# A change to a kernel

A Trainium2 kernel in raw Bass. Each change is traced through the code before it is run; then its result is given, and at the end why.

## The inputs

From the reference program:

~~~python
kernel_name = 'mk_decoder_postln_d1_seqx_r4_b4a2d5'
~~~

The reference program's inputs, by name, type and shape:

~~~text
x: float32 [32, 112, 256]
ctx_1024: float32 [32, 375, 256]
mask_Bx1xSxS2_bk1: bool [32, 1, 112, 375]
L0_attn_W: float32 [256, 256]
L0_xattn_Wq: float32 [256, 256]
L0_xattn_bq: float32 [256]
L0_xattn_Wk: float32 [256, 256]
L0_xattn_bk: float32 [256]
L0_xattn_Wv: float32 [256, 256]
L0_xattn_bv: float32 [256]
L0_xattn_Wo: float32 [256, 256]
L0_xattn_bo: float32 [256]
L0_ffn_Wr: float32 [256, 8]
L0_ffn_Wi: float32 [8, 256, 256]
L0_ffn_Wo: float32 [8, 256, 256]
~~~

## The kernel

This version passes the check below. Parts that the changes do not touch are left out, as marked.

~~~python
from contextlib import ExitStack
import concourse.bass as bass
from concourse import mybir
fp32, f32r, u8, u32 = mybir.dt.float32, mybir.dt.float32r, mybir.dt.uint8, mybir.dt.uint32
ALU = mybir.AluOpType
ACT = mybir.ActivationFunctionType
AX = mybir.AxisListType
BATCH, TOK, DIM, KEYS = 32, 112, 256, 375
HEADS, HEAD_DIM, EXPERTS = 16, 16, 8
KT = 3
KP = KEYS // KT
KEYS_EVEN = KEYS + KEYS % 2
# ... lines 13 to 26 left out
SPAN = TOK // STEP + 1
TILES = BATCH * TOK // ROWS
RING_TILES = 4
TILE_BUFFERS = 3
LAST_MIX = (TILES - 1, "m2")
PRODUCT_PLACE = (0, 1, 2, 3, 4, 5, 6, 7)
TILE_STEPS = ("lg", "m0", "m1", "m2", "m3")
THRESH = 0.01
NEPS = 1e-5
# ... lines 36 to 46 stand in the diff
STEPS = ("Sc", "self_max", "self_nmax", "self_exp", "rsum", "self_p", "sparse", "vacuum", "PT",
         "sparseT", "att", "sparse_den", "vac_scaled", "sparse_r", "x_cas", "y1", "stats1", "mom1",
         "var1", "rstd1", "x1", "ctx_hi", "ctx_lo", "x1T", "ax1T", "qT", "q0",
         "q1", "q_hi0", "q_lo0", "q_hi1", "q_lo1", "K0", "k_hi0", "k_lo0", "K1",
         "k_hi1", "k_lo1", "V0", "v0", "V1", "v1", "V2", "v2", "mask",
         "mx0", "nmaxT0", "mx1", "nmaxT1", "o_sb", "oT", "rden", "o_norm", "aT",
         "attnT", "attn_lo", "Wo", "y2", "stats2", "mom2", "var2", "rstd2", "x2",
         "x2T", "x2_hi", "x2_lo", "lg", "cross", "gate_max", "gate_exp", "gate_r", "gate_p",
         "top_p", "top_i", "top_f", "gate_a", "gate_b", "gate", "m0", "m1", "m2",
         "m3", "stats3", "mom3", "var3", "rstd3", "out")
# ... lines 57 to 77 left out
    it = b - ahead
# ... lines 79 to 81 left out
        before = it + n // len(USES) + ahead
# ... lines 83 to 85 left out
def decoder_layer(nc, x, x_T, context_T, mask, attn_w_T, wq, bq, wk, bk, wv, bv, wo, bo, wr, wi_T, wout,
                  consts, q_scratch, out):
    ctx = ExitStack()
    with ctx:
# ... lines 90 to 124 left out
        sparse_p = sb("sparse", [TOK, TOK])
        vacuum_p = sb("vacuum", [TOK, TOK])
        sparse_sum = sb("sparse_sum", [TOK, 1])
        sparse_denom = sb("sparse_den", [TOK, 1])
        sparse_recip = sb("sparse_r", [TOK, 1])
        vac_sum = sb("vac_sum", [TOK, 1])
        vac_scale = sb("vac_scaled", [TOK, 1])
        x_casimir = sb("x_cas", [TOK, DIM])
        sparse_T = sb("sparseT", [TOK, TOK])
        y1_sb = sb("y1", [TOK, DIM])
        x1 = [sb(f"x1_{k}", [TOK, DIM]) for k in range(2)]
        x1_plus = [sb(f"x1_bo{k}", [TOK, DIM]) for k in range(3)]
        x1T = sb("x1T", [128, DC, TOK])
# ... lines 138 to 243 left out
        def _(sp):
            def load_x(b):
                if b >= 2:
                    sp.wait_ge(done["att"], b - 1)
                if b >= 2:
                    sp.wait_ge(done["x_cas"], b - 1)
                sp.dma_start(xT[b % 2][:, :, :], x_T[b]).then_inc(x_in[b % 2], 16)
                sp.dma_start(x_sb[b % 2][:, :], x[b]).then_inc(x_in[b % 2], 16)
            def load_context(b):
                if b >= 2:
                    sp.wait_ge(done["ctx_lo"], b - 1)
                sp.dma_start(ctx_sb[b % 2][:, :, :], context_T[b]).then_inc(ctx_in[b % 2], 16)
            def load_mask(b):
                sp.dma_start(mask_u8[b % MASKS][:, :], mask[b]).then_inc(mask_in[b % MASKS], 16)
# ... lines 258 to 276 left out
            def high_queries_out(b):
                sp.wait_ge(done["q_hi0"], b + 1)
                sp.wait_ge(done["q_hi1"], b + 1)
                sp.dma_start(q_scratch[b % 2][0], q_hi[:, :, :, :].rearrange("p h c q -> p (h c q)").bitcast(fp32))\
                  .then_inc(q_hi_out[b % 2], 16)
            def low_queries_out(b):
                sp.wait_ge(done["q_lo0"], b + 1)
                sp.wait_ge(done["q_lo1"], b + 1)
                sp.dma_start(q_scratch[b % 2][1], q_lo[:, :, :, :].rearrange("p h c q -> p (h c q)").bitcast(fp32))\
                  .then_inc(q_lo_out[b % 2], 16)
            def stack_queries(b, third):
# ... lines 288 to 297 left out
            def stack_keys(b, n):
                if n == 0:
                    sp.wait_ge(done["k_lo0"], b + 1)
                    sp.wait_ge(done["k_lo1"], b + 1)
                if n == 1:
                    sp.wait_ge(done["k_lo1"], b + 1)
                if n == 2:
                    sp.wait_ge(done["k_lo1"], b + 1)
# ... lines 306 to 308 left out
            def neg_max_to_stack(b, c):
                if c == 0:
                    sp.wait_ge(done["nmaxT0"], b + 1)
                if c == 1:
                    sp.wait_ge(done["nmaxT1"], b + 1)
                sp.dma_start(q_stack[b % STACKS][96:97, :, :, c, :].rearrange("o p h q -> o (p h) q").bitcast(fp32),
                             nmaxT[c][:, :].bitcast(fp32)).then_inc(neg_max_in[b % STACKS][c], 16)
            def expert_weights(e):
# ... lines 317 to 328 left out
            load_x(0)
# ... lines 330 to 333 left out
            load_context(0)
            rows(wv_sb, wv, wv_in)
            rows(wq_sb, wq)
            columns(bq_col, bq)
            columns(bk_col, bk)
            columns(bv_col, bv)
            load_mask(0)
            rows(wo_sb, wo)
            rows(wr_sb, wr)
            sp.dma_start(bo_row[:, :], bo.rearrange("(a n) -> a n", a=1).broadcast_to([TOK, DIM]))\
              .then_inc(weights_in, 16)
# ... lines 345 to 356 stand in the diff
            neg_max_to_stack(1, 1); expert_weights(7); load_x(5); load_context(4); stack_keys(3, 0)
            high_queries_out(3); load_mask(3); neg_max_to_stack(2, 0); low_queries_out(3); stack_keys(3, 2)
            stack_queries(3, 0); stack_queries(3, 1); stack_queries(3, 2); stack_keys(3, 1); stack_keys(3, 3)
            neg_max_to_stack(2, 1); move_tail(0); load_x(6); load_context(5); move_head(1)
            high_queries_out(4); load_mask(4); neg_max_to_stack(3, 0); low_queries_out(4); stack_keys(4, 0)
            stack_queries(4, 0); stack_queries(4, 1); stack_queries(4, 2); load_mask(5); stack_keys(4, 1)
            stack_keys(4, 2); stack_keys(4, 3); neg_max_to_stack(3, 1)
            for it in range(FIRST_WHOLE, LAST_WHOLE + 1):
                if it == -2:
                    expert_weights(3)
                if it == 1:
                    expert_weights(7)
                if it == 0:
                    expert_weights(6)
                if it == -5:
                    expert_weights(0)
                if it + 3 > 1:
                    at(it + 3, load_mask)
# ... lines 375 to 412 left out
        def _(pool):
            nc.gpsimd.memset(minus_half[:, :], -0.5).then_inc(setup_pool, 1)
            pool.wait_ge(setup_pool, 1)
            def fill_ones(k):
                nc.gpsimd.memset(k_stack[k][96:97, :, :, :].bitcast(fp32), 1.0).then_inc(pool_filled, 1)
                pool.wait_ge(pool_filled, k + 1)
            def var1(b):
                pool.wait_ge(done["mom1"], b + 1)
                nc.gpsimd.tensor_scalar(var_eps[0][:, :], moments[0][:, 1:2], NEPS, None, ALU.add)\
                  .then_inc(done["var1"], 1)
            def rstd1(b):
                pool.wait_ge(done["var1"], b + 1)
                nc.gpsimd.tensor_tensor(rstd[0][:, :], var_eps[0][:, :], minus_half[0:TOK, :], ALU.pow)\
                  .then_inc(done["rstd1"], 1)
# ... lines 427 to 447 left out
            def mask(b):
                pool.wait_ge(mask_in[b % MASKS], turn(b, 1, MASKS))
                if b >= 2:
                    pool.wait_ge(max_ready, HEADS * (b - 1))
                nc.gpsimd.tensor_scalar(mask_add[b % 2][:, :], mask_u8[b % MASKS][0:TOK, 0:KEYS], BIG, None, ALU.mult)\
                  .then_inc(done["mask"], 1)
            def low_context(b):
                pool.wait_ge(done["ctx_hi"], b + 1)
                for c in range(DC):
                    for keys in (slice(0, 188), slice(188, KEYS_EVEN)):
                        part = nc.gpsimd.tensor_tensor(
# ... lines 459 to 465 stand in the diff
            for it in range(FIRST_WHOLE, LAST_WHOLE + 1):
                at(it + 1, var1)
                at(it + 1, rstd1)
                at(it - 2, var2)
                at(it - 2, rstd2)
                at_tile(it - 3, var3)
                at_tile(it - 3, rstd3)
                at(it + 2, low_context)
                at(it + 1, mask)
                at(it + 1, x1_bo)
            var1(29); rstd1(29); var2(26); rstd2(26); var3(21); rstd3(21); var1(30); rstd1(30); mask(29)
            low_context(30); var2(27); rstd2(27); x1_bo(29); mask(30); var3(22); rstd3(22); x1_bo(30)
            low_context(31); var1(31); rstd1(31); mask(31); var2(28); rstd2(28); var3(23); rstd3(23)
# ... lines 479 to 481 left out
        def _(act):
# ... lines 483 to 505 left out
            def nmaxT0(b):
                act.wait_ge(done["mx0"], b + 1)
                nc.scalar.activation(nmaxT[0][:, :], bank_of["mx0"][0:CHUNK_HEADS, 0:TOK],
                                     ACT.Copy, scale=-1.0).then_inc(done["nmaxT0"], 1)
            def nmaxT1(b):
                act.wait_ge(done["mx1"], b + 1)
                nc.scalar.activation(nmaxT[1][:, :], bank_of["mx1"][0:CHUNK_HEADS, 0:TOK],
                                     ACT.Copy, scale=-1.0).then_inc(done["nmaxT1"], 1)
            def ax1T(b):
                act.wait_ge(done["x1T"], b + 1)
                nc.scalar.activation(
                    x1T[:, :, :].rearrange("p c t -> p (c t)"), bank_of["x1T"][:, 0:DC * TOK], ACT.Copy)\
                      .then_inc(done["ax1T"], 1)
            def q0(b):
                if b == 0:
                    act.wait_ge(weights_in, 16 * WEIGHTS)
                act.wait_ge(done["qT"], b + 1)
                nc.scalar.activation(q_sb[:, 0, :], bank_of["qT"][:, 0 * TOK:1 * TOK], ACT.Identity,
                                     bias=bq_col[:, 0:1]).then_inc(done["q0"], 1)
            def q_hi0(b):
                act.wait_ge(done["q1"], b + 1)
                nc.scalar.activation(q_hi[:, 0, :, :], q_sb[:, :, :], ACT.Copy, scale=head_masks[:, 0:1])\
                  .then_inc(done["q_hi0"], 1)
            def k_hi0(b):
                act.wait_ge(done["K0"], b + 1)
# ... lines 531 to 536 left out
                nc.scalar.activation(k_hi[:, 0, 0:KEYS], bank_of["K0"][:, 0:KEYS], ACT.Identity, bias=bk_col[:, 0:1])\
                  .then_inc(done["k_hi0"], 1)
            def q1(b):
                if b == 0:
                    act.wait_ge(weights_in, 16 * WEIGHTS)
                act.wait_ge(done["q0"], b + 1)
                nc.scalar.activation(q_sb[:, 1, :], bank_of["qT"][:, 1 * TOK:2 * TOK], ACT.Identity,
                                     bias=bq_col[:, 1:2]).then_inc(done["q1"], 1)
            def q_hi1(b):
                act.wait_ge(done["q1"], b + 1)
                nc.scalar.activation(q_hi[:, 1, :, :], q_sb[:, :, :], ACT.Copy, scale=head_masks[:, 1:2])\
                  .then_inc(done["q_hi1"], 1)
            def k_hi1(b):
                act.wait_ge(done["K1"], b + 1)
# ... lines 551 to 558 left out
                nc.scalar.activation(k_hi[:, 1, 0:KEYS], bank_of["K1"][:, 0:KEYS], ACT.Identity, bias=bk_col[:, 1:2])\
                  .then_inc(done["k_hi1"], 1)
            def v0(b):
                act.wait_ge(done["V0"], b + 1)
                if b == STACKS - 1:
                    act.wait_ge(products_done, PRODUCT_PLACE[1] + 1)
                nc.scalar.activation(
                    v_sb[b % STACKS][0:KP, 0, :, 0:HEAD_DIM],
                    bank_of["V0"][0:KP, 0:DIM].rearrange("p (h d) -> p h d", d=HEAD_DIM), ACT.Copy)\
                      .then_inc(done["v0"], 1)
            def v1(b):
                act.wait_ge(done["V1"], b + 1)
                if b == STACKS - 1:
                    act.wait_ge(products_done, PRODUCT_PLACE[1] + 1)
                nc.scalar.activation(
                    v_sb[b % STACKS][0:KP, 1, :, 0:HEAD_DIM],
                    bank_of["V1"][0:KP, 0:DIM].rearrange("p (h d) -> p h d", d=HEAD_DIM), ACT.Copy)\
                      .then_inc(done["v1"], 1)
            def v2(b):
                act.wait_ge(done["V2"], b + 1)
                if b == STACKS - 1:
                    act.wait_ge(products_done, PRODUCT_PLACE[1] + 1)
                nc.scalar.activation(
                    v_sb[b % STACKS][0:KP, 2, :, 0:HEAD_DIM],
                    bank_of["V2"][0:KP, 0:DIM].rearrange("p (h d) -> p h d", d=HEAD_DIM), ACT.Copy)\
                      .then_inc(done["v2"], 1)
# ... lines 585 to 590 left out
            def self_exponent(b):
                act.wait_ge(done["self_nmax"], b + 1)
                nc.scalar.activation(
                    self_exp[:, :], bank_of["Sc"][0:TOK, 0:TOK], ACT.Exp, bias=self_neg_max[:, :],
                    scale=SELF_SCALE, accum_out=self_sum[:, :]).then_inc(done["self_exp"], 1)
            def sparseT(b):
                act.wait_ge(done["PT"], b + 1)
                nc.scalar.activation(sparse_T[:, :], bank_of["PT"][0:TOK, 0:TOK], ACT.Copy).then_inc(done["sparseT"], 1)
            def high_context(b):
                act.wait_ge(ctx_in[b % 2], turn(b, 1, 2))
                if b >= 2:
                    act.wait_ge(done["V2"], b - 1)
                nc.scalar.activation(
                    ctx_hi[b % 2][:, :, :].rearrange("p c t -> p (c t)"),
                    ctx_sb[b % 2][:, :, :].rearrange("p c t -> p (c t)"), ACT.Copy).then_inc(done["ctx_hi"], 1)
# ... lines 606 to 608 left out
            def attnT(b):
                act.wait_ge(done["aT"], b + 1)
                nc.scalar.activation(attn_hi[:, :], bank_of["aT"][:, 0:DC * TOK], ACT.Copy).then_inc(done["attnT"], 1)
            def x2_hi(b):
                act.wait_ge(done["x2T"], b + 1)
                for lo, hi, place_in_ring in ring_parts(b):
                    op = nc.scalar.activation(
                        x2_high[:, :, place_in_ring:place_in_ring + hi - lo],
                        bank_of["x2T"][:, 0:DC * TOK].rearrange("p (c t) -> p c t", c=DC)[:, :, lo:hi], ACT.Copy)
                op.then_inc(done["x2_hi"], 1)
            def gate_exp(t):
                act.wait_ge(done["gate_max"], t + 1)
                nc.scalar.activation(
                    gate_e[:, :], neg_logits[:, :], ACT.Exp, bias=gate_nmax[:, :],
                    scale=-1.0, accum_out=gate_sum[:, :]).then_inc(done["gate_exp"], 1)
            def high_expert(e):
                act.wait_ge(products_done, PRODUCT_PLACE[e] + 1)
                nc.scalar.activation(
# ... lines 627 to 637 stand in the diff
            nmaxT0(1); exponent(0, 9); lay_mask(0, 11); exponent(0, 10); lay_mask(1, 0); exponent(0, 11)
            high_context(3); lay_mask(1, 1); v2(1); o_sb(0); exponent(1, 0); self_exponent(4); lay_mask(1, 2)
            v0(2); exponent(1, 1); v1(2); exponent(1, 2); attnT(0); lay_mask(1, 3); lay_mask(1, 4); nmaxT1(1)
            ax1T(3); exponent(1, 3); exponent(1, 4); lay_mask(1, 5); lay_mask(1, 6); k_hi1(3); q0(3)
            exponent(1, 5); q1(3); lay_mask(1, 7); k_hi0(3); q_hi1(3); sparseT(4); exponent(1, 6)
            exponent(1, 7); lay_mask(1, 8); lay_mask(1, 9); x2_hi(0); q_hi0(3); exponent(1, 8); nmaxT0(2)
            exponent(1, 9); lay_mask(1, 10); lay_mask(1, 11); v2(2); exponent(1, 10); exponent(1, 11)
            lay_mask(2, 0); lay_mask(2, 1); high_context(4); o_sb(1); v1(3); self_exponent(5)
            for it in range(FIRST_WHOLE, LAST_WHOLE + 1):
                at(it - 1, exponent, 0)
                before_last(it - 1, lay_mask, 2)
                if it == -1:
                    high_expert(0)
                if it == -1:
                    high_expert(1)
                at(it, v0)
# ... lines 654 to 735 left out
        def _(dve):
# ... lines 737 to 762 left out
            def split_output():
                nc.vector.tensor_copy(wo_hi[:, :, :], wo_sb[:, :, :]).then_inc(split_done, 1)
                dve.wait_ge(split_done, 6)
                nc.vector.tensor_tensor(wo_lo[:, :, :], wo_sb[:, :, :], wo_hi[:, :, :].bitcast(fp32), ALU.subtract)\
                  .then_inc(split_done, 1)
            def output_bias():
                dve.wait_ge(setup_pe, 3)
                nc.vector.tensor_tensor(bo_row[:, :], psum[0:TOK, S_BANKS[0], 0:DIM], bo_row[:, :], ALU.add)\
                  .then_inc(setup_dve, 1)
            def split_router():
# ... lines 773 to 778 left out
            def low_expert(e):
# ... lines 780 to 785 left out
            def head(b, n):
                dve.wait_ge(scores_ready, HEADS * b + n + 1)
                if n == 0:
                    dve.wait_ge(done["mask"], b + 1)
# ... lines 790 to 795 left out
            def self_max(b):
                dve.wait_ge(done["Sc"], b + 1)
                nc.vector.tensor_reduce(self_top[:, :], bank_of["Sc"][0:TOK, 0:TOK], AX.X, ALU.max, negate=True)\
                  .then_inc(done["self_max"], 1)
            def self_nmax(b):
                dve.wait_ge(done["self_max"], b + 1)
                nc.vector.tensor_scalar(self_neg_max[:, :], self_top[:, :], SELF_SCALE, None, ALU.mult)\
                  .then_inc(done["self_nmax"], 1)
            def rsum(b):
                dve.wait_ge(done["self_exp"], b + 1)
                nc.vector.reciprocal(self_rsum[:, :], self_sum[:, :]).then_inc(done["rsum"], 1)
            def self_p(b):
                dve.wait_ge(done["rsum"], b + 1)
                nc.vector.tensor_scalar(self_probs[:, :], self_exp[:, :], self_rsum[:, :], None, ALU.mult)\
                  .then_inc(done["self_p"], 1)
            def sparse(b):
                dve.wait_ge(done["self_p"], b + 1)
                nc.vector.scalar_tensor_tensor(
                    out=sparse_p[:, :], in0=self_probs[:, :], scalar=THRESH, in1=self_probs[:, :],
                    op0=ALU.is_ge, op1=ALU.mult, accum_out=sparse_sum[:, :]).then_inc(done["sparse"], 1)
            def vacuum(b):
                dve.wait_ge(done["self_p"], b + 1)
                nc.vector.scalar_tensor_tensor(
                    out=vacuum_p[:, :], in0=self_probs[:, :], scalar=THRESH, in1=self_probs[:, :],
                    op0=ALU.is_lt, op1=ALU.mult, accum_out=vac_sum[:, :]).then_inc(done["vacuum"], 1)
            def sparse_den(b):
                dve.wait_ge(done["sparse"], b + 1)
                nc.vector.tensor_scalar(sparse_denom[:, :], sparse_sum[:, :], 1e-9, None, ALU.add)\
                  .then_inc(done["sparse_den"], 1)
            def vac_scaled(b):
                dve.wait_ge(done["vacuum"], b + 1)
                nc.vector.tensor_scalar(vac_scale[:, :], vac_sum[:, :], 0.01, None, ALU.mult)\
                  .then_inc(done["vac_scaled"], 1)
            def sparse_r(b):
                dve.wait_ge(done["sparse_den"], b + 1)
                nc.vector.reciprocal(sparse_recip[:, :], sparse_denom[:, :]).then_inc(done["sparse_r"], 1)
            def x_cas(b):
                dve.wait_ge(done["vac_scaled"], b + 1)
                nc.vector.scalar_tensor_tensor(
                    out=x_casimir[:, :], in0=w_sum[:, :], scalar=vac_scale[:, :], in1=x_sb[b % 2][:, :],
                    op0=ALU.mult, op1=ALU.add).then_inc(done["x_cas"], 1)
            def y1(b):
                dve.wait_ge(done["att"], b + 1)
                dve.wait_ge(done["x_cas"], b + 1)
                dve.wait_ge(done["sparse_r"], b + 1)
                nc.vector.scalar_tensor_tensor(
                    out=y1_sb[:, :], in0=bank_of["att"][0:TOK, 0:DIM], scalar=sparse_recip[:, :],
                    in1=x_casimir[:, :], op0=ALU.mult, op1=ALU.add).then_inc(done["y1"], 1)
            def stats1(b):
                dve.wait_ge(done["y1"], b + 1)
                nc.vector.bn_stats(stats[0][:, :], y1_sb[:, :]).then_inc(done["stats1"], 1)
            def mom1(b):
                dve.wait_ge(done["stats1"], b + 1)
                nc.vector.bn_aggr(moments[0][:, :], stats[0][:, :]).then_inc(done["mom1"], 1)
# ... lines 850 to 857 left out
                nc.vector.tensor_tensor(attn_lo[:, :], bank_of["aT"][:, 0:DC * TOK], attn_hi[:, :].bitcast(fp32),
                                        ALU.subtract).then_inc(done["attn_lo"], 1)
# ... lines 860 to 874 left out
            def normalize_x1(b):
                dve.wait_ge(done["rstd1"], b + 1)
                nc.vector.tensor_scalar(x1[b % 2][:, :], y1_sb[:, :], moments[0][:, 0:1], rstd[0][:, :],
                                        ALU.subtract, ALU.mult).then_inc(done["x1"], 1)
# ... lines 879 to 888 left out
            def q_lo0(b):
                dve.wait_ge(done["q_hi0"], b + 1)
                nc.vector.scalar_tensor_tensor(
                    out=q_lo[:, 0, :, :], in0=q_sb[:, :, :], scalar=head_masks[:, 0:1],
                    in1=q_hi[:, 0, :, :].bitcast(fp32), op0=ALU.mult, op1=ALU.subtract).then_inc(done["q_lo0"], 1)
            def k_lo0(b):
                dve.wait_ge(done["k_hi0"], b + 1)
                nc.vector.scalar_tensor_tensor(
                    out=k_lo[:, 0, 0:KEYS], in0=bank_of["K0"][:, 0:KEYS], scalar=bk_col[:, 0:1],
                    in1=k_hi[:, 0, 0:KEYS].bitcast(fp32), op0=ALU.add, op1=ALU.subtract).then_inc(done["k_lo0"], 1)
            def q_lo1(b):
                dve.wait_ge(done["q_hi1"], b + 1)
                nc.vector.scalar_tensor_tensor(
                    out=q_lo[:, 1, :, :], in0=q_sb[:, :, :], scalar=head_masks[:, 1:2],
                    in1=q_hi[:, 1, :, :].bitcast(fp32), op0=ALU.mult, op1=ALU.subtract).then_inc(done["q_lo1"], 1)
            def k_lo1(b):
                dve.wait_ge(done["k_hi1"], b + 1)
                nc.vector.scalar_tensor_tensor(
                    out=k_lo[:, 1, 0:KEYS], in0=bank_of["K1"][:, 0:KEYS], scalar=bk_col[:, 1:2],
                    in1=k_hi[:, 1, 0:KEYS].bitcast(fp32), op0=ALU.add, op1=ALU.subtract).then_inc(done["k_lo1"], 1)
# ... lines 909 to 917 left out
            def y2(b):
                dve.wait_ge(done["Wo"], b + 1)
                nc.vector.tensor_tensor(y2_sb[:, :], bank_of["Wo"][0:TOK, 0:DIM], x1_plus[b % 3][:, :], ALU.add)\
# ... lines 921 to 976 left out
                    dve.wait_ge(head_in[t % TILE_BUFFERS], turn(t, 1, TILE_BUFFERS))
                    dve.wait_ge(tail_in[t % TILE_BUFFERS], turn(t, 1, TILE_BUFFERS))
                    if t > 0:
                        dve.wait_ge(done["out"], t)
                nc.vector.scalar_tensor_tensor(
                    out=mix[:, :], in0=mix_bank(t, f"m{e // 2}")[0:ROWS, (e % 2) * DIM:(e % 2 + 1) * DIM],
                    scalar=gates[t % 2][:, e:e + 1], in1=mix[:, :] if e else x2_tile[t % TILE_BUFFERS][:, :],
                    op0=ALU.mult, op1=ALU.add).then_inc(mixed, 1)
# ... lines 985 to 998 stand in the diff
            stats1(3); head(1, 12); head(1, 13); mom1(3); rsum(4); rden(0); o_norm(0); normalize_x1(3)
            head(1, 14); head(1, 15); self_p(4); attn_rest(0); sparse(4); head(2, 0); head(2, 1); y2(0)
            vacuum(4); stats2(0); head(2, 2); mom2(0); head(2, 3); k_lo1(3); vac_scaled(4); head(2, 4)
            head(2, 5); k_lo0(3); normalize_x2(0); sparse_den(4); x_cas(4); sparse_r(4); head(2, 6)
            head(2, 7); x2_lo(0); head(2, 8); y1(4); head(2, 9); q_lo0(3); q_lo1(3); head(2, 10); stats1(4)
            self_max(5); self_nmax(5); head(2, 11); head(2, 12); rsum(5); head(2, 13); mom1(4); rden(1)
            o_norm(1); self_p(5); head(2, 14); vacuum(5); sparse(5); head(2, 15); attn_rest(1)
            normalize_x1(4); vac_scaled(5); low_expert(7); y2(1); stats2(1); mom2(1)
            for it in range(FIRST_WHOLE, LAST_WHOLE + 1):
                at(it, head, 0)
                at_last(it - 1, lay_last, 7)
                if it == 1:
                    low_expert(5)
# ... lines 1012 to 1014 left out
                at(it + 2, x_cas)
# ... lines 1016 to 1152 left out
        def _(pe):
            pe.wait_ge(consts_in, 16)
            def sum_attn_w():
# ... lines 1156 to 1161 left out
            def open_blocks():
                for bank in ST_BANKS:
                    for j in range(4):
                        mm = nc.tensor.matmul(psum[:, bank, j * TOK:(j + 1) * TOK], ident, ident[:, 0:TOK],
                                              start=(j == 0), stop=True, skip_group_check=True)
                mm.then_inc(setup_pe, 1)
            def sum_values_bias():
# ... lines 1169 to 1186 left out
            def scores(b, n):
# ... lines 1188 to 1196 left out
                if n == 1 and b > 0:
                    pe.wait_ge(done["nmaxT1"], b)
# ... lines 1199 to 1235 left out
            def Sc(b):
# ... lines 1237 to 1239 left out
                    mm = nc.tensor.matmul(bank_of["Sc"][0:TOK, 0:TOK], xT[b % 2][:, c, :], xT[b % 2][:, c, :],
                                          start=(c == 0), stop=(c == DC - 1))
                mm.then_inc(done["Sc"], 1)
            def PT(b):
                pe.wait_ge(done["sparse"], b + 1)
                free("PT", b)
                nc.tensor.transpose(bank_of["PT"][0:TOK, 0:TOK], sparse_p[:, :], ident[0:TOK, 0:TOK]).then_inc(done["PT"], 1)
            def att(b):
                free("att", b)
                nc.tensor.matmul(bank_of["att"][0:TOK, 0:DIM], sparse_T[:, :], x_sb[b % 2][:, :],
                                 start=True, stop=True).then_inc(done["att"], 1)
            def x1T_(b):
# ... lines 1252 to 1254 left out
                    mm = nc.tensor.transpose(bank_of["x1T"][:, c * TOK:(c + 1) * TOK],
                                             x1[b % 2][:, c * 128:(c + 1) * 128], ident[0:TOK, 0:TOK])
                mm.then_inc(done["x1T"], 1)
            def x2T_(b):
# ... lines 1259 to 1261 left out
                    mm = nc.tensor.transpose(bank_of["x2T"][:, c * TOK:(c + 1) * TOK],
                                             x2[b % 2][:, c * 128:(c + 1) * 128], ident[0:TOK, 0:TOK])
                mm.then_inc(done["x2T"], 1)
            def qT(b):
# ... lines 1266 to 1270 left out
                        mm = nc.tensor.matmul(bank_of["qT"][:, r * TOK:(r + 1) * TOK],
                                              wq_sb[:, c, r * 128:(r + 1) * 128], x1T[:, c, :],
                                              start=(c == 0), stop=(c == DC - 1))
                mm.then_inc(done["qT"], 1)
            def K0(b):
# ... lines 1276 to 1282 left out
                    mm = nc.tensor.matmul(bank_of["K0"][:, 0:KEYS_EVEN], w_part[:, c, 0 * 128:1 * 128],
                                          x_part[:, c, :], start=(n == 0), stop=(n == 3 * DC - 1))
                mm.then_inc(done["K0"], 1)
            def K1(b):
# ... lines 1287 to 1293 left out
                    mm = nc.tensor.matmul(bank_of["K1"][:, 0:KEYS_EVEN], w_part[:, c, 1 * 128:2 * 128],
                                          x_part[:, c, :], start=(n == 0), stop=(n == 3 * DC - 1))
                mm.then_inc(done["K1"], 1)
            def V0(b):
# ... lines 1298 to 1303 left out
                    mm = nc.tensor.matmul(bank_of["V0"][0:KP, 0:DIM], x_part[:, c, 0 * KP:1 * KP],
                                          w_part[:, c, :], start=(n == 0), stop=(n == 3 * DC - 1))
                mm.then_inc(done["V0"], 1)
            def V1(b):
# ... lines 1308 to 1313 left out
                    mm = nc.tensor.matmul(bank_of["V1"][0:KP, 0:DIM], x_part[:, c, 1 * KP:2 * KP],
                                          w_part[:, c, :], start=(n == 0), stop=(n == 3 * DC - 1))
                mm.then_inc(done["V1"], 1)
            def V2(b):
# ... lines 1318 to 1323 left out
                    mm = nc.tensor.matmul(bank_of["V2"][0:KP, 0:DIM], x_part[:, c, 2 * KP:3 * KP],
                                          w_part[:, c, :], start=(n == 0), stop=(n == 3 * DC - 1))
                mm.then_inc(done["V2"], 1)
            def mx0(b):
                pe.wait_ge(max_ready, HEADS * b + 8)
                free("mx0", b)
                nc.tensor.transpose(bank_of["mx0"][0:CHUNK_HEADS, 0:TOK], nmax[:, 0:CHUNK_HEADS], ident[0:TOK, 0:TOK])\
                  .then_inc(done["mx0"], 1)
            def mx1(b):
                pe.wait_ge(max_ready, HEADS * (b + 1))
                nc.tensor.transpose(bank_of["mx1"][0:CHUNK_HEADS, 0:TOK], nmax[:, CHUNK_HEADS:HEADS], ident[0:TOK, 0:TOK])\
                  .then_inc(done["mx1"], 1)
# ... lines 1336 to 1340 left out
            def aT(b):
# ... lines 1342 to 1348 left out
                mm.then_inc(done["aT"], 1)
            def Wo(b):
# ... lines 1351 to 1355 left out
                    mm = nc.tensor.matmul(bank_of["Wo"][0:TOK, 0:DIM], attn[:, c * TOK:(c + 1) * TOK],
                                          w_part[:, c, :], start=(n == 0), stop=(n == 3 * DC - 1))
                mm.then_inc(done["Wo"], 1)
            def expert_product(e):
# ... lines 1360 to 1402 left out
            def m0(t):
                if t == 0:
                    pe.wait_ge(we_lo_done, EXPERTS)
                mix_experts(t, "m0")
            def m1(t):
                if t == 0:
                    pe.wait_ge(we_lo_done, EXPERTS)
                mix_experts(t, "m1")
            def m2(t):
                if t == 0:
                    pe.wait_ge(we_lo_done, EXPERTS)
                mix_experts(t, "m2")
            def m3(t):
# ... lines 1416 to 1428 stand in the diff
            scores(1, 8); score_block(0, 9); scores(1, 9); score_block(0, 10); att(3); scores(1, 10); Sc(4)
            score_block(0, 11); V2(1); scores(1, 11); scores(1, 12); weigh_values(0, 1); score_block(1, 0)
            scores(1, 13); score_block(1, 1); V0(2); oT(0); V1(2); score_block(1, 2); scores(1, 14)
            scores(1, 15); aT(0); K1(3); mx1(1); x1T_(3); scores(2, 0); score_block(1, 3); score_block(1, 4)
            scores(2, 1); Wo(0); qT(3); scores(2, 2); scores(2, 3); score_block(1, 5); K0(3); scores(2, 4)
            PT(4); scores(2, 5); score_block(1, 6); score_block(1, 7); weigh_values(1, 0); scores(2, 6)
            scores(2, 7); x2T_(0); att(4); score_block(1, 8); scores(2, 8); mx0(2); score_block(1, 9)
            scores(2, 9); Sc(5); scores(2, 10); V2(2); scores(2, 11); score_block(1, 10); score_block(1, 11)
            V1(3); scores(2, 12); weigh_values(1, 1); scores(2, 13); V0(3); score_block(2, 0)
            score_block(2, 1); oT(1); scores(2, 14); expert_product(7); scores(2, 15); aT(1)
            score_block(2, 2); score_block(2, 3); mx1(2); Wo(1); scores(3, 0); x1T_(4); score_block(2, 4)
            scores(3, 1); score_block(2, 5); K0(4); scores(3, 2); K1(4); scores(3, 3); score_block(2, 6)
            for it in range(FIRST_WHOLE, LAST_WHOLE + 1):
                at(it, scores, 4)
                at(it + 1, qT)
# ... lines 1444 to 1450 stand in the diff
                at(it, scores, 6)
                at(it - 1, score_block, 8)
                at(it, scores, 7)
                at(it - 2, x2T_)
                at(it + 2, PT)
                at(it - 1, weigh_values, 0)
                at(it, mx0)
                at(it, scores, 8)
# ... lines 1459 to 1461 left out
                at(it + 2, att)
                at(it - 1, score_block, 10)
                at(it, V2)
                at(it, scores, 10)
                at(it - 1, score_block, 11)
                at(it + 1, V1)
                at(it, scores, 11)
                at(it + 3, Sc)
                if it == -3:
                    open_blocks()
                if it == -3:
# ... lines 1473 to 1486 stand in the diff
                at(it, score_block, 1)
                at_tile(it - 2, m0)
                if it == 2:
                    expert_product(7)
                at(it, score_block, 2)
                at(it, scores, 15)
                at(it - 1, aT)
                at_tile(it - 2, m1)
                at(it, score_block, 3)
                at(it, mx1)
                if it == 0:
# ... lines 1498 to 1504 stand in the diff
                at(it, score_block, 4)
                at(it + 1, scores, 1)
                at(it, score_block, 5)
                at(it + 2, K0)
                if it == -2:
                    sum_values_bias()
                at(it + 1, scores, 2)
                at(it + 2, K1)
                at(it + 1, scores, 3)
                at(it, score_block, 6)
            scores(28, 4); score_block(27, 7); qT(29); scores(28, 5); scores(28, 6); m3(21); scores(28, 7)
            score_block(27, 8); score_block(27, 9); PT(30); x2T_(26); weigh_values(27, 0); mx0(28)
            scores(28, 8); att(30); score_block(27, 10); lg(22); scores(28, 9); V2(28); score_block(27, 11)
            Sc(31); scores(28, 10); scores(28, 11); weigh_values(27, 1); V0(29); scores(28, 12); oT(27)
            scores(28, 13); score_block(28, 0); score_block(28, 1); V1(29); aT(27); m0(22); scores(28, 14)
            scores(28, 15); Wo(27); m1(22); score_block(28, 2); score_block(28, 3); scores(29, 0); mx1(28)
            K0(30); scores(29, 1); scores(29, 2); m2(22); x1T_(30); score_block(28, 4); score_block(28, 5)
# ... lines 1522 to 1586 left out
~~~

## The check

Each version is built for the chip and then run in the instruction-level simulator with its race detector on. The run must end, and the outputs must be finite and agree with the reference within bounds. A version can fail by a data race, a semaphore race, a deadlock, NaN or inf, wrong values, a read of memory that it has not written, or a refusal by the build. The simulator fills memory that was never written with NaN and refuses most reads of bytes that still belong to an earlier tile.

## Change 1, to the kernel above

~~~diff
--- before.py
+++ after.py
@@ -36,11 +36,11 @@
 SELF_SCALE = DIM ** -0.5
 Q_SCALE = HEAD_DIM ** -0.5
 S_BANKS, ST_BANKS, O_BANK, G_BANKS = (0, 1), (2, 3), 4, (5, 6, 7)
-USES = [("qT", 1, "G0"), ("m3", -3, "G2"), ("E2", 1, "G1"), ("E6", -1, "G1"), ("x2T", -2, "G1"),
+USES = [("qT", 1, "G0"), ("m3", -3, "G2"), ("E2", 0, "G1"), ("E6", -1, "G1"), ("x2T", -2, "G1"),
         ("PT", 2, "G0"), ("mx0", 0, "G2"), ("lg", -2, "G1"), ("att", 2, "G0"), ("V2", 0, "G2"),
-        ("V1", 1, "G0"), ("Sc", 3, "G1"), ("E3", 1, "G0"), ("E0", 2, "G2"), ("V0", 1, "G2"),
-        ("E4", 1, "G1"), ("m0", -2, "G1"), ("E7", -2, "G1"), ("aT", -1, "G2"), ("m1", -2, "G0"),
-        ("E5", 0, "G1"), ("Wo", -1, "G2"), ("m2", -2, "G1"), ("E1", 2, "G1"), ("x1T", 2, "G0"),
+        ("E3", 0, "G0"), ("V1", 1, "G0"), ("Sc", 3, "G1"), ("E0", 1, "G2"), ("V0", 1, "G2"),
+        ("E4", 0, "G1"), ("m0", -2, "G1"), ("E7", -2, "G1"), ("aT", -1, "G2"), ("m1", -2, "G0"),
+        ("E5", 0, "G1"), ("Wo", -1, "G2"), ("m2", -2, "G1"), ("E1", 1, "G1"), ("x1T", 2, "G0"),
         ("K0", 2, "G2"), ("K1", 2, "G1")]
 RELEASED = {"qT": "q1", "x2T": "x2_lo", "PT": "sparseT", "mx0": "nmaxT0", "lg": "gate_max", "att": "y1", "V2": "v2", "V1": "v1", "Sc": "self_exp", "V0": "v0", "aT": "attn_lo", "Wo": "y2", "x1T": "ax1T", "K0": "k_lo0", "K1": "k_lo1"}
 FIRST_WHOLE, LAST_WHOLE = 3, BATCH - 5
@@ -345,12 +345,12 @@
             load_x(1)
             load_context(1)
             load_mask(1)
-            load_x(2); expert_weights(0); expert_weights(1); expert_weights(2); expert_weights(3)
-            load_mask(2); expert_weights(4); high_queries_out(0); low_queries_out(0); stack_queries(0, 0)
-            expert_weights(5); stack_queries(0, 1); stack_queries(0, 2); load_context(2); stack_keys(0, 0)
-            stack_keys(0, 1); stack_keys(0, 2); stack_keys(0, 3); load_x(3); stack_keys(1, 0)
-            stack_keys(1, 3); high_queries_out(1); neg_max_to_stack(0, 0); low_queries_out(1)
-            stack_keys(1, 2); stack_queries(1, 1); stack_queries(1, 0); stack_queries(1, 2); stack_keys(1, 1)
+            load_x(2); expert_weights(0); expert_weights(1); load_mask(2); high_queries_out(0); low_queries_out(0)
+            stack_queries(0, 0); stack_queries(0, 1); stack_queries(0, 2); stack_keys(0, 0); stack_keys(0, 1)
+            stack_keys(0, 2); stack_keys(0, 3); expert_weights(2); expert_weights(3); expert_weights(4)
+            load_context(2); load_x(3); stack_keys(1, 0); high_queries_out(1); neg_max_to_stack(0, 0)
+            low_queries_out(1); expert_weights(5); stack_keys(1, 3); stack_queries(1, 1); stack_queries(1, 0)
+            stack_keys(1, 2); stack_queries(1, 2); stack_keys(1, 1)
             load_context(3); expert_weights(6); neg_max_to_stack(0, 1); load_x(4); high_queries_out(2)
             low_queries_out(2); stack_keys(2, 0); stack_queries(2, 0); neg_max_to_stack(1, 0)
             stack_keys(2, 2); stack_queries(2, 2); stack_queries(2, 1); stack_keys(2, 1); stack_keys(2, 3)
@@ -459,7 +459,7 @@
                             ctx_lo[b % 2][:, c, keys], ctx_sb[b % 2][:, c, keys],
                             ctx_hi[b % 2][:, c, keys].bitcast(fp32), ALU.subtract)
                 part.then_inc(done["ctx_lo"], 1)
-            fill_ones(0); fill_ones(1); var1(0); rstd1(0); low_context(0); low_context(1); var1(1); rstd1(1); mask(0)
+            fill_ones(0); fill_ones(1); var1(0); rstd1(0); low_context(0); low_context(1); mask(0); var1(1); rstd1(1)
             mask(1); low_context(2); var1(2); x1_bo(0); x1_bo(1); rstd1(2)
             mask(2); low_context(3); var1(3); rstd1(3); var2(0); x1_bo(2); rstd2(0); x1_bo(3); mask(3)
             low_context(4)
@@ -627,11 +627,11 @@
                     we_hi[:, :, e * DIM:(e + 1) * DIM],
                     bank_of[f"E{e}"].rearrange("p (c n) -> p c n", c=DC), ACT.Copy).then_inc(we_hi_done, 1)
             last_fill_of_ones(); self_exponent(0); sparseT(0); high_context(0); ax1T(0); high_context(1); q0(0); q1(0); q_hi1(0)
-            q_hi0(0); self_exponent(1); high_expert(0); high_expert(1); k_hi0(0); sparseT(1); k_hi1(0); v0(0)
-            high_expert(2); v1(0); self_exponent(2); high_expert(3); high_expert(4); ax1T(1); k_hi0(1)
-            k_hi1(1); q0(1); q1(1); q_hi1(1); q_hi0(1); sparseT(2); nmaxT0(0); lay_mask(0, 0)
-            self_exponent(3); v2(0); high_context(2); high_expert(5); lay_mask(0, 1); v0(1); exponent(0, 0)
-            exponent(0, 1); lay_mask(0, 2); lay_mask(0, 3); v1(1); exponent(0, 2); exponent(0, 3); nmaxT1(0)
+            q_hi0(0); self_exponent(1); k_hi0(0); k_hi1(0); sparseT(1); high_expert(0); v0(0); v1(0)
+            self_exponent(2); ax1T(1); high_expert(1); q0(1); q1(1); q_hi1(1); q_hi0(1); k_hi0(1)
+            sparseT(2); k_hi1(1); high_expert(2); self_exponent(3); high_expert(3); nmaxT0(0); high_expert(4)
+            lay_mask(0, 0); v2(0); high_context(2); lay_mask(0, 1); v0(1); exponent(0, 0)
+            exponent(0, 1); lay_mask(0, 2); lay_mask(0, 3); v1(1); high_expert(5); exponent(0, 2); exponent(0, 3); nmaxT1(0)
             lay_mask(0, 4); lay_mask(0, 5); ax1T(2); exponent(0, 4); k_hi1(2); exponent(0, 5); lay_mask(0, 6)
             q0(2); q1(2); q_hi0(2); q_hi1(2); k_hi0(2); exponent(0, 6); sparseT(3); lay_mask(0, 7)
             lay_mask(0, 8); high_expert(6); exponent(0, 7); exponent(0, 8); lay_mask(0, 9); lay_mask(0, 10)
@@ -985,14 +985,15 @@
             self_max(0); self_nmax(0); rsum(0); self_p(0); vacuum(0); sparse(0); sparse_den(0); vac_scaled(0)
             sparse_r(0); column_sums(); x_cas(0); y1(0); stats1(0); mom1(0); split_keys(); normalize_x1(0)
             split_values(); self_max(1); self_nmax(1); q_lo1(0); q_lo0(0); rsum(1); self_p(1); sparse(1)
-            vacuum(1); split_output(); vac_scaled(1); low_expert(0); low_expert(1); sparse_den(1); x_cas(1)
-            output_bias(); split_router(); k_lo0(0); k_lo1(0); sparse_r(1); y1(1); low_expert(2); self_max(2)
-            stats1(1); mom1(1); self_nmax(2); rsum(2); low_expert(3); normalize_x1(1); head(0, 0)
-            low_expert(4); head(0, 1); self_p(2); head(0, 2); sparse(2); vacuum(2); k_lo0(1); k_lo1(1)
-            head(0, 3); head(0, 4); sparse_den(2); head(0, 5); head(0, 6); vac_scaled(2); head(0, 7)
-            head(0, 8); self_max(3); sparse_r(2); self_nmax(3); q_lo1(1); q_lo0(1); rsum(3); self_p(3)
-            vacuum(3); x_cas(2); head(0, 9); head(0, 10); y1(2); stats1(2); head(0, 11); low_expert(5)
-            vac_scaled(3); mom1(2); head(0, 12); head(0, 13); head(0, 14); sparse(3); head(0, 15)
+            k_lo0(0); k_lo1(0); vacuum(1); vac_scaled(1); sparse_den(1); x_cas(1); output_bias()
+            split_router(); sparse_r(1); y1(1); stats1(1); mom1(1); low_expert(0); split_output()
+            self_max(2); self_nmax(2); normalize_x1(1); rsum(2); low_expert(1); head(0, 0); head(0, 1)
+            self_p(2); sparse(2); head(0, 2); q_lo1(1); q_lo0(1); k_lo0(1); vacuum(2); head(0, 3)
+            head(0, 4); k_lo1(1); head(0, 5); sparse_den(2); head(0, 6); vac_scaled(2); low_expert(2)
+            head(0, 7); self_max(3); sparse_r(2); self_nmax(3); x_cas(2); head(0, 8); y1(2); rsum(3); self_p(3)
+            vacuum(3); head(0, 9); low_expert(3); head(0, 10); stats1(2); low_expert(4)
+            head(0, 11); vac_scaled(3); mom1(2); head(0, 12); head(0, 13); head(0, 14); sparse(3); head(0, 15)
+            low_expert(5)
             normalize_x1(2); head(1, 0); head(1, 1); k_lo1(2); head(1, 2); head(1, 3); q_lo0(2); q_lo1(2)
             k_lo0(2); head(1, 4); head(1, 5); head(1, 6); head(1, 7); low_expert(6); sparse_den(3); head(1, 8)
             head(1, 9); head(1, 10); x_cas(3); self_max(4); self_nmax(4); sparse_r(3); y1(3); head(1, 11)
@@ -1416,13 +1417,14 @@
                 if t == 0:
                     pe.wait_ge(we_lo_done, EXPERTS)
                 mix_experts(t, "m3")
-            Sc(0); sum_attn_w(); PT(0); att(0); open_blocks(); x1T_(0); Sc(1); qT(0); expert_product(0)
-            expert_product(1); PT(1); K0(0); sum_values_bias(); K1(0); V0(0); att(1); expert_product(2); V1(0)
-            Sc(2); expert_product(3); expert_product(4); scores(0, 0); scores(0, 1); K0(1); scores(0, 2)
-            x1T_(1); K1(1); qT(1); scores(0, 3); scores(0, 4); scores(0, 5); scores(0, 6); PT(2); Sc(3)
-            scores(0, 7); scores(0, 8); att(2); scores(0, 9); mx0(0); V2(0); scores(0, 10); expert_product(5)
-            V0(1); scores(0, 11); scores(0, 12); score_block(0, 0); score_block(0, 1); scores(0, 13); V1(1)
-            scores(0, 14); scores(0, 15); score_block(0, 2); score_block(0, 3); mx1(0); K1(2); x1T_(2)
+            Sc(0); sum_attn_w(); PT(0); att(0); open_blocks(); x1T_(0); Sc(1); qT(0); K0(0); K1(0)
+            sum_values_bias(); PT(1); expert_product(0); att(1); V0(0); V1(0); Sc(2); x1T_(1)
+            expert_product(1); scores(0, 0); scores(0, 1); qT(1); scores(0, 2); K0(1); PT(2); scores(0, 3)
+            scores(0, 4); K1(1); scores(0, 5); scores(0, 6); expert_product(2); scores(0, 7); Sc(3)
+            scores(0, 8); att(2); scores(0, 9); expert_product(3); mx0(0); expert_product(4); scores(0, 10)
+            V2(0); scores(0, 11); V0(1); scores(0, 12); score_block(0, 0); score_block(0, 1); scores(0, 13)
+            V1(1); scores(0, 14); scores(0, 15); expert_product(5); score_block(0, 2); score_block(0, 3)
+            mx1(0); K1(2); x1T_(2)
             score_block(0, 4); scores(1, 0); score_block(0, 5); scores(1, 1); qT(2); scores(1, 2)
             scores(1, 3); K0(2); PT(3); scores(1, 4); score_block(0, 6); scores(1, 5); expert_product(6)
             scores(1, 6); score_block(0, 7); score_block(0, 8); scores(1, 7); weigh_values(0, 0); mx0(1)
@@ -1444,7 +1446,7 @@
                 at(it, scores, 5)
                 at_tile(it - 3, m3)
                 at(it - 1, score_block, 7)
-                if it == -1:
+                if it == 0:
                     expert_product(2)
                 if it == 1:
                     expert_product(6)
@@ -1473,14 +1475,14 @@
                     sum_attn_w()
                 at(it - 1, weigh_values, 1)
                 at(it, scores, 12)
+                if it == 0:
+                    expert_product(3)
                 if it == -1:
-                    expert_product(3)
-                if it == -2:
                     expert_product(0)
                 at(it, score_block, 0)
                 at(it, scores, 13)
                 at(it + 1, V0)
-                if it == -1:
+                if it == 0:
                     expert_product(4)
                 at(it - 1, oT)
                 at(it, scores, 14)
@@ -1498,7 +1500,7 @@
                     expert_product(5)
                 at(it - 1, Wo)
                 at_tile(it - 2, m2)
-                if it == -2:
+                if it == -1:
                     expert_product(1)
                 at(it + 2, x1T_)
                 at(it + 1, scores, 0)
~~~

### Trace

1. Hunks in order.
   - USES: E2 1→0, E3 1→0 and moved ahead of V1 in G0, E0 2→1, E4 1→0, E1 2→1. This touches the three G banks and every `free`.
   - SP prologue: `expert_weights(2..5)` move after the stack loads of item 0, and the item 1 stack loads are permuted.
   - Pool: `mask(0)` goes before `var1(1)`.
   - ACT: high experts come later, `k_hi0(0)`, `k_hi1(0)` and the q steps of item 1 earlier.
   - DVE: `k_lo0(0)`, `k_lo1(0)` earlier, low experts later, and `split_output()` is now behind `output_bias(); split_router()`.
   - PE prologue: products later.
   - Whole loop: the `if it ==` values of products 0 to 4 change.

2. Do the new `if it ==` values agree with USES? E2, E3, E4 have ahead 0 and `it == 0`. E0 and E1 have ahead 1 and `it == -1`. E5 stays at 0. Each gives index 0. The loop starts at `FIRST_WHOLE` = 3, so these branches do not run there. Consistent.

3. Does PE order match USES order per bank?
   - G0 by USES: PT0 att0 x1T0 | qT0 PT1 att1 V1(0) x1T1 | qT1 PT2 att2 E3 V1(1) x1T2. The PE prologue issues exactly this.
   - G1: Sc0 | Sc1 K1(0) | Sc2 E1 K1(1) | E2 Sc3 E4 E5 K1(2) | E6. PE: the same.
   - G2: K0(0) | E0 V0(0) K0(1) | mx0(0) V2(0) V0(1) K0(2). PE: the same.

   No bank use is out of turn.

4. Does `att` still get its wait for sparse_T? It has only `free("att", b)`, and its predecessor in G0 is still PT(b), released by `sparseT`. Kept.

5. Releases around the moved products.
   - E1 needs self_exp of item 2. ACT has `self_exponent(2)` before `high_expert(1)`.
   - E2 needs `k_lo1(1)`, on DVE between heads 4 and 5 of item 0. PE issues K1(1) before scores 5, and ACT reaches `k_hi1(1)` after `sparseT(2)`, whose PT(2) is earlier on PE. It advances.
   - E3 needs `y1(2)`, which DVE issues after head 8. att(2) follows scores(0,8) on PE. It advances.
   - E4 needs self_exp of item 3, whose `self_nmax(3)` follows head 7.
   - E5 needs the release of E4; `low_expert(4)` is behind head 10.

   No cycle shows among printed lines. Products run 0 to 7, as `PRODUCT_PLACE` says.

6. Single buffers of the self path. self_exp is rewritten by `self_exponent(3)` after `self_nmax(3)`, which follows `rsum(2)` and `self_p(2)` on DVE. `vacuum(3)` writes vac_sum after `vac_scaled(2)` has read it. `vac_scaled(3)` comes after `x_cas(2)`, and `y1(2)` after `normalize_x1(1)`. The sparse_p rewrite of item b waits through self_exp(b), which ACT issues after `sparseT(b-1)`, hence after PT(b-1). All hold.

7. q_sb, q_hi, q_lo of item 1. qT(1) follows x1T_(1), which needs `normalize_x1(1)`, behind `q_lo1(0); q_lo0(0)` on DVE. PE also passes scores(0,0) before qT(1). The lines of `scores` that wait for the stacks are left out, so the ordering with the DMA out of q_hi rests on them. The relation is the same kind as before, with one score less in front.

8. SP. `stack_keys(1, 0)` still leads the other parts of item 1, and it waits both k_lo0 and k_lo1. `load_x(3)` sits behind `expert_weights(4)`; Sc(3) needs it, and E2 precedes Sc(3) on PE. The waits in `expert_weights` are left out. If number 4 needs no product later than 2, this advances. `neg_max_to_stack(0, 0)` precedes `expert_weights(5)`, but mx0(0) precedes product 5 on PE. Fine.

9. Pool. `mask(0)` waits mask_in, loaded early by `load_mask(0)`. No wait on a later step. Closed.

10. `split_output()` against `split_router()`. The printed body of the first is: copy to wo_hi with `.then_inc(split_done, 1)`, then `dve.wait_ge(split_done, 6)`, then the subtraction that reads wo_hi, incrementing again. The constant is absolute, not a parameter, so it encodes a place in the program. In the old order wo_hi's copy is the increment that makes 6, so five increments precede it and the subtraction makes 7. Old `split_router` came next. Its lines 773 to 778 are left out, but it stands in the same family and has room for a copy, a wait and a subtraction. In the old order its copy would make 8 and its wait would name 8.

11. The new order by hand: after the key and value splits split_done is 5, and no split stands between them and the router. If the router uses this semaphore, its copy makes 6 and a wait for 8 stands. The increments that could lift it, from wo_hi and wo_lo, sit later on the same in-order DVE queue. VectorE is a strict FIFO, as the Trainium skill's VectorE queue description in "TensorE: Matmul & The Clock Gate" says, so nothing passes the wait. DVE stops before `sparse_r(1)`.

12. The other reading: the router's wait is low enough to pass. Then split_done is already 7 before wo_hi's copy, and `wait_ge(split_done, 6)` no longer covers it. The subtraction would read wo_hi on the same engine with no effective wait, which the Trainium skill's VectorE page ("VectorE: DVE Perf Modes") says is not safe. Only a router on another semaphore escapes both.

13. Other readers of split_done. K0, V0 and Wo on PE have their waits left out. A threshold of 7 for Wo would then be met by other increments as well. That is secondary.

14. Weighing: the bank schedule, product order and buffer reuse agree in print. The unadjusted absolute count 6, with the two splits swapped, is the fault met first. The expected form is a DVE wait for a count that only later DVE instructions provide, so every engine stalls in the prologue. The remaining doubt is that the router's lines are unseen. Forecast: deadlock, with a race on wo_hi as the lesser possibility.

Verdict before the run: it deadlocks (chance of passing: 22 in 100).

### Result

The version passed the check.

## Why change 1 passed

A near version deadlocked:

~~~text
DeadlockException: Deadlock detected!
simulate(): machine quiescent with 36 timeline(s) still parked — deadlock:
  core 0 I-130: parked on SemWait { wait: SyncWait { sync_type: semaphore, id: 212, ant_name: Some("nmaxT0_done"), wait_mode: sem_ge_imm, wait_value: Some(1), wait_reg: None }, receive_overhead_ns: 0 }
  core 0 I-1500: parked on SemWait { wait: SyncWait { sync_type: semaphore, id: 187, ant_name: Some("ctx_hi_done"), wait_mode: sem_ge_imm, wait_value: Some(3), wait_reg: None }, receive_overhead_ns: 35 }
[cut]
~~~

From that version to this one:

~~~diff
--- before.py
+++ after.py
@@ -991,6 +991,6 @@
             self_p(2); sparse(2); head(0, 2); q_lo1(1); q_lo0(1); k_lo0(1); vacuum(2); head(0, 3)
             head(0, 4); k_lo1(1); head(0, 5); sparse_den(2); head(0, 6); vac_scaled(2); low_expert(2)
-            head(0, 7); self_max(3); sparse_r(2); self_nmax(3); head(0, 8); rsum(3); self_p(3)
-            vacuum(3); x_cas(2); low_expert(3); head(0, 9); head(0, 10); y1(2); stats1(2); low_expert(4)
+            head(0, 7); self_max(3); sparse_r(2); self_nmax(3); x_cas(2); head(0, 8); y1(2); rsum(3); self_p(3)
+            vacuum(3); head(0, 9); low_expert(3); head(0, 10); stats1(2); low_expert(4)
             head(0, 11); vac_scaled(3); mom1(2); head(0, 12); head(0, 13); head(0, 14); sparse(3); head(0, 15)
             low_expert(5)
@@ -1422,5 +1422,5 @@
             expert_product(1); scores(0, 0); scores(0, 1); qT(1); scores(0, 2); K0(1); PT(2); scores(0, 3)
             scores(0, 4); K1(1); scores(0, 5); scores(0, 6); expert_product(2); scores(0, 7); Sc(3)
-            scores(0, 8); att(2); expert_product(3); scores(0, 9); mx0(0); expert_product(4); scores(0, 10)
+            scores(0, 8); att(2); scores(0, 9); expert_product(3); mx0(0); expert_product(4); scores(0, 10)
             V2(0); scores(0, 11); V0(1); scores(0, 12); score_block(0, 0); score_block(0, 1); scores(0, 13)
             V1(1); scores(0, 14); scores(0, 15); expert_product(5); score_block(0, 2); score_block(0, 3)
~~~

The delicate place is product 3. In G0, E3 follows att(2), and `"att": "y1"` makes `y1(2)` its release. PE queues `scores(0, 10)` behind `expert_product(3)`, and `head` waits `scores_ready` for `HEADS * b + n + 1`, so head(0, 10) needs product 3 issued. DVE must therefore reach `y1(2)` before head(0, 10), and also before `low_expert(3)`, which likely needs product 3's result. The line that holds is `x_cas(2); head(0, 8); y1(2); rsum(3)`.

The near version had `low_expert(3); head(0, 9); head(0, 10); y1(2)` on DVE and `att(2); expert_product(3); scores(0, 9)` on PE. Product 3 waited for y1(2), y1(2) stood behind head(0, 9), and head(0, 9) needed scores(0, 9) behind product 3. `low_expert(3)` likely stopped DVE first. The message names only waiters, which fit: ACT stuck at `high_expert(3)` never reaches `nmaxT0(0)` or `high_context(2)`, so `nmaxT0_done` stays below 1 and `ctx_hi_done` below 3.

Moving product 3 behind scores(0, 9) alone would not cure it, since head(0, 10) would still precede y1(2) (not run). The rule, from the code, is that in-order queues joined by waits must not form a cycle.

On a chip. No chip run of this version is shown, and a pass in the simulator leaves that open.

The trace in hindsight. Step 10 went wrong. It took `dve.wait_ge(split_done, 6)` as proof of a place in the program, then put `split_router` in "the same family" and gave it a copy making 8 and a wait for 8. None of that was printed, and step 14 made it the leading fault although step 12 had named the escape, a router on another semaphore. The printed neighbour `output_bias` increments `setup_dve`, so standing among the splits does not imply `split_done`. The pass rules out step 11's blocking wait in the simulator. Step 12's race was not reported either.

Step 5 did reach the real place: E3 needs y1(2), issued after head 8. It closed with "It advances" without stating that y1(2) must stand ahead of head(0, 10) and `low_expert(3)`, the margin the near version lacked. The bank orders in step 3 recount correctly.

To carry over. When a product is moved in hand-ordered engine queues, find the instruction that releases its bank and check that it precedes, on its own queue, every instruction that needs the product or anything queued behind it. An absolute semaphore count justifies a question, not a finding, until the swapped helper is known to use that semaphore.
